# A change to a kernel

A Trainium2 kernel in raw Bass. Each change is traced through the code before it is run; then its result is given, and at the end why.

## The kernel

This version passes the check below. Parts that the changes do not touch are left out, as marked.

~~~python
from contextlib import ExitStack, contextmanager
import concourse.bass as bass
from concourse import mybir
ALU = mybir.AluOpType
ACT = mybir.ActivationFunctionType
AX = mybir.AxisListType
F32, F16, BF16, F8 = mybir.dt.float32, mybir.dt.float16, mybir.dt.bfloat16, mybir.dt.float8e4
I32, U8 = mybir.dt.int32, mybir.dt.uint8
P = 128
NODES, EDGES, D, HEADS = 6250, 100000, 96, 4
DH = D // HEADS
TILES = -(-NODES // P)
LAST = NODES - (TILES - 1) * P
GROUP = 2 * P
GROUPS = -(-NODES // GROUP)
WIDE = GROUPS * GROUP
PAIRS = (TILES + 1) // 2
BTILES = 2 * PAIRS
RUN = 36
CAP = P * RUN
SCAN = 125
COLS = EDGES // SCAN
CHUNK = 5
CHUNKS = GROUPS // CHUNK
AV = D + HEADS + 1
RING = 7
# ... lines 27 to 31 left out
EPS_LN, EPS_ATT, EPS_MSG = 1e-5, 1e-8, 1e-7
STEPS, ALPHA, BETA = 10, 0.1, 0.9
THETA = BETA ** STEPS + ALPHA * sum(BETA ** i for i in range(STEPS))
class Sig:
    def __init__(self, ctx, nc, name):
        self.sem = ctx.enter_context(nc.semaphore(name))
        self.count = 0
        self.frames = []
    def now(self, more=0):
        value = self.count + more
        for i, per in self.frames:
            if per:
                value = i * per + value
        return self, value
    def by(self, ins, n=1):
        ins.then_inc(self.sem, n)
        self.count += n
        return self.now()
def wait(eng, *tokens):
    for sig, value in tokens:
        if not isinstance(value, int) or value > 0:
            eng.wait_ge(sig.sem, value)
def settle(eng, spare):
    eng.sem_inc(spare.sem, 1)
class Net:
    def __init__(self, nc, ctx):
        self.nc = nc
        self.v, self.a, self.pe, self.pool, self.sp = nc.vector, nc.scalar, nc.tensor, nc.gpsimd, nc.sync
        self.sigs = []
        def sig(name):
            self.sigs.append((name, Sig(ctx, nc, name)))
            return self.sigs[-1][1]
        self.sv, self.sa, self.se, self.sg = sig("sv"), sig("sa"), sig("se"), sig("sg")
# ... lines 65 to 77 stand in the diff
    def buf(self, ctx, name, shape, dt):
        return ctx.enter_context(self.nc.sbuf_tensor(name, shape, dt))
    def bank(self, ctx, name, dt=F32):
        return ctx.enter_context(self.nc.psum_tensor(name, [P, 2048 // mybir.dt.size(dt)], dt))
    def V(self, ins):
        return self.sv.by(ins)
    def A(self, ins):
        return self.sa.by(ins)
    def E(self, ins):
        return self.se.by(ins)
    def G(self, ins):
        return self.sg.by(ins)
    def meet(self, *engines):
        own = [(self.v, self.sv), (self.a, self.sa), (self.pe, self.se), (self.pool, self.sg)]
        for e in engines:
            for _, s in own:
                wait(e, s.now())
    @contextmanager
    def loop(self, trips, **per):
        start = {n: s.count for n, s in self.sigs}
        if self.se.frames:
            for e in (self.v, self.a, self.pe, self.pool, self.sp):
                settle(e, self.spare)
        with self.nc.Fori(0, trips) as i:
            for n, s in self.sigs:
                s.frames.append((i, per.get(n, 0)))
            yield i
        found = {n: s.count - start[n] for n, s in self.sigs if s.count != start[n]}
        if found != per:
            raise ValueError(f"increments in one pass: {found}")
        for n, s in self.sigs:
            s.frames.pop()
            s.count = start[n] + trips * per.get(n, 0)
def over(ap, n):
    return ap.unsqueeze(2).to_broadcast([ap.shape[0], ap.shape[1], n])
def under(ap, n):
    return ap.unsqueeze(1).to_broadcast([ap.shape[0], n, ap.shape[1]])
def layernorm_relu(n, s):
    v, a = n.v, n.a
    m, var, rstd = s.col
    n.meet(v, a)
    t = n.V(v.tensor_reduce(m[:], s.X[:], AX.X, ALU.add))
    wait(v, t)
    t = n.V(v.tensor_scalar(m[:], m[:], 1.0 / D, None, ALU.mult))
    wait(v, t)
    t = n.V(v.tensor_tensor(s.H[:], s.X[:], over(m[:], D), ALU.subtract))
    wait(a, t)
    t = n.A(a.square(s.T, s.H[:]))
    wait(v, t)
    t = n.V(v.tensor_reduce(var[:], s.T, AX.X, ALU.add))
    wait(v, t)
    t = n.V(v.tensor_scalar(var[:], var[:], 1.0 / D, EPS_LN, ALU.mult, ALU.add))
    t = inv_sqrt(n, rstd, var, t)
    wait(v, t)
    return n.V(v.scalar_tensor_tensor(s.H[:], s.H[:], 0.0, over(rstd[:], D), ALU.max, ALU.mult))
def inv_sqrt(n, y, x, t):
    wait(n.a, t)
    t = n.A(n.a.sqrt(y[:], x[:]))
    wait(n.v, t)
    return n.V(n.v.reciprocal(y[:], y[:]))
def linear(n, s, name, src, w, cols, bias, finish, **per):
    a, pe, nc = n.a, n.pe, n.nc
    rows_in = D + 1 if bias else D
    n.meet(n.v, a, pe, n.pool)
    with ExitStack() as ctx:
        tr = [n.bank(ctx, f"{name}_tr{i}") for i in range(2)]
        mm = [n.bank(ctx, f"{name}_mm{i}") for i in range(4)]
        with n.loop(BODIES, **per) as i:
            n.meet(n.v, a, pe)
# ... lines 147 to 165 left out
def bucket_edges(n, s, src_in, dst_in):
    v, a, pe, pool, sp, nc = n.v, n.a, n.pe, n.pool, n.sp, n.nc
    with ExitStack() as ctx:
# ... lines 169 to 172 left out
        first = n.buf(ctx, "first", [1, GROUPS], I32)
# ... lines 174 to 182 left out
        bt = n.buf(ctx, "bt", [P, TILES, RUN], BF16)
# ... lines 184 to 191 left out
        sp.dma_start(dall[:], dst_in.rearrange("(p e) -> p e", p=SCAN)).then_inc(n.ld.sem, 16)
        n.ld.count += 16
        wait(v, n.ld.now())
        for g in range(GROUPS):
            t = n.V(v.tensor_scalar(junk[:], dall[:], float(g * GROUP), None, ALU.is_lt, ALU.add,
                                    accum_out=below[:, g:g + 1]))
# ... lines 198 to 203 left out
        t = n.V(v.tensor_copy(first[:], first_f[:]))
        wait(sp, t)
        for g in range(GROUPS):
            at = sp.value_load(first[0:1, g:g + 1], min_val=0, max_val=EDGES - CAP)
            for buf_, arr in ((es, src_in), (ed, dst_in)):
                sp.dma_start(buf_[:, g, :], arr[bass.ds(at, CAP)].rearrange("(p r) -> p r", p=P)).then_inc(n.ld.sem, 16)
        n.ld.count += 32 * GROUPS
        t = n.G(pool.iota(base[:], [[GROUP, GROUPS]], base=0, channel_multiplier=0,
# ... lines 212 to 216 left out
        wait(v, n.ld.now())
        t = n.V(v.tensor_tensor(dloc[:], ed[:], over(base[:], RUN), ALU.subtract))
        wait(v, t)
        t = n.V(v.tensor_scalar(valid[:], dloc[:], float(GROUP - 1), None, ALU.is_le))
        wait(v, t)
        t = n.V(v.scalar_tensor_tensor(valid[:], dloc[:], 0.0, valid[:], ALU.is_ge, ALU.mult))
        wait(v, t)
        n.V(v.tensor_scalar(dloc[:], dloc[:], 1.0, None, ALU.add))
        t = n.V(v.tensor_scalar(ti[:], es[:], P - 1, None, ALU.bitwise_and))
        wait(v, t)
        t = n.V(v.tensor_scalar(sloc[:], ti[:], 1.0, None, ALU.add))
# ... lines 228 to 230 left out
        t = n.V(v.scalar_tensor_tensor(tile1[:], ti[:], 1.0, valid[:], ALU.add, ALU.mult))
        number = s.count1[:, 0:TILES]
        flat = "p k r -> p (k r)"
        with n.loop(GROUPS, sv=5 + RUN, sg=2, se=1 + RUN, sa=1) as g:
            n.meet(v, a, pe, pool)
            t_b = n.V(v.tensor_tensor(bt[:], over(number, RUN), under(tile1[:, g, :], TILES), ALU.is_equal))
            wait(v, t_b)
            wait(pool, t_b)
            for i, val in enumerate((sloc, dloc)):
                t_vals = n.G(pool.tensor_tensor(vals[:, :, i, :], bt[:].rearrange("p k r -> p r k"),
                                                over(val[:, g, :], TILES), ALU.mult))
            t = n.V(v.tensor_tensor_scan(seen[:].rearrange(flat), keep[:].rearrange(flat), bt[:].rearrange(flat), 0.0,
                                         ALU.mult, ALU.add))
            wait(pe, t)
            t = n.E(pe.matmul(pp[:, 0:TILES], s.tri[:], seen[:, :, RUN - 1], start=True, stop=True))
            wait(v, t)
            t = n.V(v.tensor_tensor(prod[:], seen[:], over(pp[:, 0:TILES], RUN), ALU.add))
            wait(v, t)
            t = n.V(v.tensor_tensor(prod[:], prod[:], bt[:], ALU.mult))
            wait(v, t)
            t = n.V(v.tensor_reduce(rank[:], prod[:].rearrange("p k r -> p r k"), AX.X, ALU.add))
            wait(v, t)
            for r in range(RUN):
                t = n.V(v.tensor_scalar(onerank[:, r, :], s.count1[:, 0:P], rank[:, r:r + 1], None, ALU.is_equal))
                if r == 0:
                    wait(pe, t_vals)
                wait(pe, t)
                te = n.E(pe.matmul(po[:, 0:2 * TILES], onerank[:, r, :], vals[:, r, :, :].rearrange("p i k -> p (i k)"),
                                   start=r == 0, stop=r == RUN - 1))
            wait(a, te)
            n.A(a.activation(s.slots[:, :, 0:TILES, g],
                             po[:, 0:2 * TILES].rearrange("p (i k) -> p i k", i=2), ACT.Copy))
        n.meet(v, a, pe, pool)
        t = n.V(v.tensor_scalar(base[:], base[:], -1.0, None, ALU.add))
        wait(v, t)
        n.V(v.scalar_tensor_tensor(s.idx[:], s.slots[:, 1, :, :], 1.0,
                                   under(base[:], BTILES), ALU.max, ALU.add))
        t = n.V(v.tensor_scalar(s.slotmax[:], s.slots[:, 0, :, :].rearrange("p k g -> p (k g)"), 0.5, None,
                                ALU.is_gt, ALU.add, accum_out=s.full[:]))
        wait(pe, t)
        t = n.E(pe.matmul(pc[0:1, 0:1], s.ones[:, 0:1], s.full[:], start=True, stop=True))
# ... lines 272 to 471 stand in the diff
    if not panels:
        wait(sp, n.done.now())
    def body(i):
        used0, free0, done0 = n.used.now(), n.free.now(), n.done.now()
        for r in range(RING):
            if panels or r == RING - 1:
                wait(sp, (n.done, done0[1] + (r + 1) - RING))
            else:
                wait(sp, (n.used, used0[1] + (r + 1) - (RING - 1)))
            settle(sp, n.spare)
            slot = s.ring[:, r, :]
            if panels:
                src = mat[RING * i + r, :, 0:PANEL]
                n.ring[r].by(sp.dma_start(slot, src), 16)
            else:
                src = mat[r * RING:(r + 1) * RING, :, bass.ds(i * (RING * P), RING * P)].rearrange("t p e -> p t e")
                n.ring[r].by(sp.dma_start(slot.rearrange("p (t e) -> p t e", t=RING), src), 16)
        w8 = s.ring[:].bitcast(F8)
        if panels:
            for r in range(RING):
                wait(pe, n.ring[r].now(), (n.free, free0[1] + (r + 1) - RING))
                settle(pe, n.spare)
                w = w8[:, r, :].rearrange("p (k e) -> p k e", e=P)
                for k in range(TILES):
                    t = pe.matmul(ps[r][:, 0:cols], w[:, k, :], U[:, k, 0:cols], start=k == 0, stop=k == TILES - 1)
                t = n.done.by(t)
                finish(i, r, ps[r], t)
        else:
            ends = []
            for r in range(RING):
                wait(pe, n.ring[r].now())
                settle(pe, n.spare)
                w = w8[:, r, :].rearrange("p (t j e) -> p t j e", t=RING, j=RING)
                for q in range(RING):
                    for j in range(RING):
                        if r == 0 and q == 0:
                            wait(pe, (n.free, free0[1] + (j + 1) - RING))
                            settle(pe, n.spare)
                        t = pe.matmul(ps[j][:, 0:cols], w[:, q, j, :], U[:, r * RING + q, 0:cols],
                                      start=r == q == 0, stop=r == q == RING - 1)
                        if r == q == RING - 1:
                            ends.append(n.done.by(t))
                if r < RING - 1:
                    n.used.by(t)
# ... lines 516 to 518 left out
def split16(n, src, U, at, t):
    v, a = n.v, n.a
    hi = U[:, :, at:at + D]
    wait(a, t)
    t = n.A(a.activation(hi, src, ACT.Copy))
# ... lines 524 to 526 left out
    return n.A(a.activation(U[:, :, at + D:at + 2 * D], src, ACT.Copy, scale=LO))
def softmax_dense(n, s, ps):
    v, a = n.v, n.a
    t_h = layernorm_relu(n, s)
    with ExitStack() as ctx:
# ... lines 532 to 539 left out
        t = n.A(a.activation(s.T, s.H[:], ACT.Exp))
# ... lines 541 to 565 left out
        with n.loop(BODIES, used=RING - 1, free=RING, done=RING, sv=7 * RING, sa=RING,
                    **{f"ring{r}": 16 for r in range(RING)}) as i:
# ... lines 568 to 593 left out
def appnp_dense(n, s, ps):
# ... lines 595 to 597 left out
    with ExitStack() as ctx:
# ... lines 599 to 625 left out
        per = dict(free=RING, done=RING, sv=2 * RING, sa=4 * RING,
# ... lines 627 to 673 left out
        with n.loop(BODIES, sv=2 * RING, sa=RING, **ring_per) as i:
# ... lines 675 to 689 left out
        for part in range(3):
# ... lines 691 to 710 left out
        with n.loop(BODIES, sv=3 * RING, sa=RING, **ring_per) as i:
# ... lines 712 to 733 left out
def split_q_keep_kv(n, s, kvall, qf):
    def finish(i, j, p_, t):
        tile = bass.ds(RING * i + j, 1)
        v, a = n.v, n.a
        wait(v, t, n.sv.now())
# ... lines 739 to 741 left out
        for part in range(3):
# ... lines 743 to 750 left out
def gnn(nc, x_in, src_in, dst_in, qw, kw, vw, w1, b1, w31, b31, w32, b32, out):
    with ExitStack() as top:
        n = Net(nc, top)
        v, a, pe, pool, sp = n.v, n.a, n.pe, n.pool, n.sp
        s = Store()
        s.kv_d = nc.dram_tensor("kv_rows", [NODES, 2 * D], F32).ap()
        s.c_d = nc.dram_tensor("adjacency", [BTILES, P, WIDE], U8).ap()
        s.t_d = nc.dram_tensor("adjacency_t", [BTILES, P, WIDE], U8).ap()
        s.X = n.buf(top, "X", [P, TILES, D], F32)
        s.H = n.buf(top, "H", [P, TILES, D], F32)
        s.R = n.buf(top, "T", [P, BTILES, D], F32)
        s.T = s.R[:, 0:TILES, :]
        s.ident = n.buf(top, "ident", [P, P], F32)
        s.identb = n.buf(top, "identb", [P, P], BF16)
        s.count1 = n.buf(top, "count1", [P, GROUP], BF16)
        s.tri = n.buf(top, "tri", [P, P], BF16)
        s.ones = n.buf(top, "ones", [P, P], F32)
        s.odeg = n.buf(top, "odeg", [P, BTILES], F32)
        s.ideg = n.buf(top, "ideg", [P, TILES], F32)
        s.most = n.buf(top, "most_all", [P, 1], F32)
        s.full = n.buf(top, "full", [P, 1], F32)
        fits = n.buf(top, "fits", [1, 1], I32)
        s.filled = n.buf(top, "filled", [1, 1], F32)
        s.col = [n.buf(top, f"col{i}", [P, TILES], F32) for i in range(3)]
# ... lines 775 to 778 left out
        t = n.V(v.memset(s.X[:, TILES - 1, :], 0.0))
        for i, w in enumerate((qw, kw, vw)):
            sp.dma_start(wq[:, i * D:(i + 1) * D], w).then_inc(n.ld.sem, 16)
        for b_, w, bias in zip(wl, (w1, w31, w32), (b1, b31, b32)):
            sp.dma_start(b_[0:D, :], w).then_inc(n.ld.sem, 16)
            sp.dma_start(b_[D:D + 1, :], bias.rearrange("(a n) -> a n", a=1)).then_inc(n.ld.sem, 16)
        sp.dma_start(s.X[:, 0:TILES - 1, :],
                     x_in[0:NODES - LAST, :].rearrange("(k p) f -> p k f", p=P)).then_inc(n.ld.sem, 16)
        wait(sp, t)
        sp.dma_start(s.X[0:LAST, TILES - 1, :], x_in[NODES - LAST:NODES, :]).then_inc(n.ld.sem, 16)
        n.ld.count += 16 * 11
        t_loaded = n.ld.now()
        n.G(pool.memset(s.ones[:], 1.0))
        n.G(pool.memset(s.ident[:], 0.0))
        t = n.G(pool.iota(s.count1[:], [[1, GROUP]], base=1, channel_multiplier=0,
                          allow_small_or_imprecise_dtypes=True))
        wait(pool, t)
        n.G(pool.affine_select(out=s.ident[:], in_=s.ident[:], compare_op=ALU.not_equal, fill=1.0, base=0,
                               pattern=[[-1, P]], channel_multiplier=1))
        t_const = n.G(pool.affine_select(out=s.tri[:], in_=s.ones[:], compare_op=ALU.is_gt, fill=0.0, base=0,
                                         pattern=[[1, P]], channel_multiplier=-1))
        wait(v, t_const, t_loaded)
        n.V(v.tensor_copy(s.identb[:], s.ident[:]))
        n.V(v.memset(s.aT[D:D + 1, :], 1.0))
        wait(pe, t_const, t_loaded)
        wait(a, t_loaded)
        layernorm_relu(n, s)
        with ExitStack() as ctx:
            s.q3 = n.buf(ctx, "q3", [P, BTILES, 3, D], BF16)
            s.slots = n.buf(ctx, "slots", [P, 2, BTILES, GROUPS], F32)
            s.idx = n.buf(ctx, "idx", [P, BTILES, GROUPS], I32)
            s.slotmax = n.buf(ctx, "slotmax", [P, BTILES * GROUPS], BF16)
            n.V(v.memset(s.q3[:, TILES:BTILES, :, :], 0.0))
            n.V(v.memset(s.slots[:, :, TILES:BTILES, :], 0.0))
            with ExitStack() as c2:
                kvall = n.buf(c2, "kvall", [P, TILES, 2 * D], F32)
                qf = n.buf(c2, "qf", [P, D], F32)
                linear(n, s, "qkv", s.H, wq, 3 * D, False, split_q_keep_kv(n, s, kvall, qf),
                       sv=7 * RING, sa=3, se=2 * RING)
                wait(sp, n.sv.now())
                sp.dma_start(s.kv_d[0:NODES - LAST, :].rearrange("(k p) f -> p k f", p=P),
                             kvall[:, 0:TILES - 1, :]).then_inc(n.ld.sem, 16)
                sp.dma_start(s.kv_d[NODES - LAST:NODES, :], kvall[0:LAST, TILES - 1, :]).then_inc(n.ld.sem, 16)
                n.ld.count += 32
# ... lines 823 to 829 stand in the diff
            wait(pe, n.sv.now())
            t = n.E(pe.matmul(pf[0:1, 0:P], s.most[:], s.ident[:], start=True, stop=True))
            wait(v, t)
            t = n.V(v.tensor_reduce(high[:], pf[0:1, 0:P], AX.X, ALU.max))
            wait(v, t)
            t = n.V(v.tensor_scalar(high[:], high[:], EXACT, None, ALU.is_le))
            wait(v, t)
            t = n.V(v.tensor_scalar(s.filled[:], s.filled[:], float(EDGES), None, ALU.is_equal))
            wait(v, t)
            t = n.V(v.tensor_tensor(fits[:], s.filled[:], high[:], ALU.mult))
            for e in (v, a, pe, pool, sp):
                wait(e, t)
            dense = nc.values_load(fits[0:1, 0:1], min_val=0, max_val=1)
            n.meet(v, a, pe, pool, sp)
        before = [sig.count for _, sig in n.sigs]
        with nc.If(dense > 0):
            dense_layers(n, s, wl, out)
        for (_, sig), count in zip(n.sigs, before):
            sig.count = count
        with nc.Else():
            edge_layers(n, s, wq, wl, src_in, dst_in, out)
def add_attention(n, s):
    t = n.V(n.v.tensor_tensor(s.X[:], s.X[:], s.H[:], ALU.add))
    wait(n.v, t)
    n.V(n.v.tensor_tensor(s.X[:], s.X[:], s.T, ALU.add))
def store_x(n, s, out):
    wait(n.sp, n.sv.now())
    n.sp.dma_start(out[0:NODES - LAST, :].rearrange("(k p) f -> p k f", p=P),
                   s.X[:, 0:TILES - 1, :]).then_inc(n.ld.sem, 16)
    n.sp.dma_start(out[NODES - LAST:NODES, :], s.X[0:LAST, TILES - 1, :]).then_inc(n.ld.sem, 16)
    n.ld.count += 32
    wait(n.sp, n.ld.now())
def dense_layers(n, s, wl, out):
    add_attention(n, s)
    with ExitStack() as ctx:
        s.ring = n.buf(ctx, "ring", [P, RING, PANEL], U8)
        with ExitStack() as banks:
            ps = [n.bank(banks, f"sum1_{j}") for j in range(RING)]
            softmax_dense(n, s, ps)
        linear(n, s, "l1", s.T, wl[0], D, True, add_to_x(n, s), sv=RING, sa=3, se=2 * RING)
        with ExitStack() as banks:
            ps = [n.bank(banks, f"sum2_{j}") for j in range(RING)]
            appnp_dense(n, s, ps)
            gcn_dense(n, s, ps)
        linear(n, s, "l3a", s.T, wl[1], D, True, relu_to_h(n, s), sa=3 + RING, se=2 * RING)
        with ExitStack() as banks:
            ps = [n.bank(banks, f"sum3_{j}") for j in range(RING)]
            gcn_second_dense(n, s, ps)
        linear(n, s, "l3b", s.T, wl[2], D, True, relu_add_to_x(n, s), sv=RING, sa=3, se=2 * RING)
    store_x(n, s, out)
class Edges:
    def __init__(self, n, s, ctx, src_in, dst_in):
        self.n, self.s = n, s
        self.src = n.buf(ctx, "e_src", [SCAN, COLS], I32)
        self.dst = n.buf(ctx, "e_dst", [SCAN, COLS], I32)
        self.ix = n.buf(ctx, "e_ix", [SCAN, 2], I32)
        self.rel = n.buf(ctx, "e_rel", [SCAN, 1], F32)
        self.hot = n.buf(ctx, "e_hot", [SCAN, P], F32)
        self.count0 = n.buf(ctx, "e_count0", [SCAN, P], F32)
        self.row = n.buf(ctx, "e_row", [SCAN, 3 * D], F32)
        self.msg = n.buf(ctx, "e_msg", [SCAN, 2 * D + 1], F32)
        self.sc = n.buf(ctx, "e_sc", [SCAN, HEADS], F32)
        self.acc = n.buf(ctx, "e_acc", [P, TILES, 2 * D + 1], F32)
        self.ps = n.bank(ctx, "e_ps")
        self.m_d = n.nc.dram_tensor("e_pairs", [TILES * P, 2 * D + 1], F32).ap()
        self.u_d = n.nc.dram_tensor("e_rows", [TILES * P, D], F32).ap()
        for b, arr in ((self.src, src_in), (self.dst, dst_in)):
            n.sp.dma_start(b[:], arr.rearrange("(p e) -> p e", p=SCAN)).then_inc(n.ld.sem, 16)
        n.ld.count += 32
        n.V(n.v.tensor_scalar(self.count0[:], s.count1[0:SCAN, 0:P], 1.0, None, ALU.subtract))
        wait(n.v, n.ld.now())
        wait(n.pool, n.ld.now())
    def publish(self, table, rows):
        n = self.n
        n.meet(n.sp)
        n.sp.dma_start(table.rearrange("(k p) f -> p k f", p=P), rows).then_inc(n.ld.sem, 16)
        n.ld.count += 16
        for e in (n.v, n.a, n.pool):
            wait(e, n.ld.now())
    def sum(self, loads, key, width, message=None, **per):
# ... lines 910 to 914 left out
        per = {"sv": per.get("sv", 0) + 1 + 3 * TILES, "sa": per.get("sa", 0), "se": TILES,
               "sg": len(loads), "kv0": 16 * len(loads)}
        with n.loop(COLS, **{k: c for k, c in per.items() if c}) as e:
# ... lines 918 to 925 left out
            wait(v, n.kv[0].now())
            wait(a, n.kv[0].now())
            wait(pe, n.kv[0].now())
            if message is not None:
                message()
            with n.loop(TILES, sv=3, se=1) as b:
# ... lines 932 to 938 left out
                part = acc[:, bass.ds(b, 1), :].rearrange("p a d -> p (a d)")
                n.V(v.tensor_tensor(part, part, self.ps[:, 0:width], ALU.add))
        n.meet(v, a, pe, pool)
def edge_layers(n, s, wq, wl, src_in, dst_in, out):
    v, a, nc = n.v, n.a, n.nc
    with ExitStack() as ctx:
# ... lines 945 to 951 left out
        n.sp.dma_start(q_d.rearrange("(k p) f -> p k f", p=P), qkv[:]).then_inc(n.ld.sem, 16)
        n.ld.count += 16
        for e in (v, a, n.sp, n.pool):
            wait(e, n.ld.now())
    with ExitStack() as ctx:
        E = Edges(n, s, ctx, src_in, dst_in)
        E.q_d = q_d
        kv = n.buf(ctx, "e_kv", [SCAN, 3 * D], F32)
        wide = n.buf(ctx, "e_wide", [P, TILES, 2 * D + 1], F32)
# ... lines 961 to 1008 left out
        with n.loop(STEPS, sv=1 + COLS * (1 + 3 * TILES) + 2, se=COLS * TILES, sg=COLS, kv0=16 * COLS, ld=16):
# ... lines 1010 to 1018 left out
        for name, w, finish, per in (("e_l3a", wl[1], relu_to_h, dict(sa=3 + RING)),
                                     ("e_l3b", wl[2], relu_add_to_x, dict(sv=RING, sa=3))):
# ... lines 1021 to 1032 left out
def kernel(**inputs):
# ... lines 1034 to 1038 left out
    for name in _INS:
        arr = np.ascontiguousarray(inputs[name])
        arrays[f"in_{name}_dram"] = arr
        args.append(nc.dram_tensor(f"in_{name}_dram", arr.shape, mybir.dt.from_np(arr.dtype), kind="ExternalInput").ap())
    for i, (shape, dtype) in enumerate(_OUTS):
        args.append(nc.dram_tensor(f"out_{i}_dram", shape, mybir.dt.from_np(np.dtype(dtype)), kind="ExternalOutput").ap())
# ... lines 1045 to 1047 left out
~~~

## The check

Each version is built for the chip and then run in the instruction-level simulator with its race detector on. The run must end, and the outputs must be finite and agree with the reference within bounds. A version can fail by a data race, a semaphore race, a deadlock, NaN or inf, wrong values, a read of memory that it has not written, or a refusal by the build. The simulator fills memory that was never written with NaN and refuses most reads of bytes that still belong to an earlier tile.

## Change 1, to the kernel above

~~~diff
--- before.py
+++ after.py
@@ -65,13 +65,12 @@
         self.ld = sig("ld")
         self.kv = [sig("kv0"), sig("kv1")]
         self.row = sig("row")
-        self.stored = sig("stored")
         self.spare = Sig(ctx, nc, "spare")
         self.used = sig("used")
         self.free = sig("free")
         self.done = sig("done")
         self.ring = [sig(f"ring{r}") for r in range(RING)]
-        for s, start in ((self.se, 1), (self.stored, 1), (self.used, RING - 1), (self.free, RING),
+        for s, start in ((self.se, 1), (self.used, RING - 1), (self.free, RING),
                          (self.done, RING)):
             self.pe.sem_inc(s.sem, start)
             s.count = start
@@ -272,200 +271,227 @@
         wait(v, t)
         n.V(v.tensor_copy(s.filled[:], pc[0:1, 0:1]))
         n.meet(v, a, pe, pool)
-def attention_and_adjacency(n, s):
-    v, a, pe, pool, sp = n.v, n.a, n.pe, n.pool, n.sp
-    with ExitStack() as ctx:
-        ix = [n.buf(ctx, f"ix{i}", [P, GROUPS], I32) for i in range(2)]
-        sd = [n.buf(ctx, f"sd{i}", [P, 2, GROUPS], F32) for i in range(2)]
-        q3 = [n.buf(ctx, f"q3_{i}", [P, 3, D], BF16) for i in range(2)]
-        kv = [n.buf(ctx, f"kv_{i}", [P, GROUPS, 2 * D], F32) for i in range(2)]
-        row = [n.buf(ctx, f"row_{i}", [P, WIDE], F8) for i in range(2)]
-        col = [n.buf(ctx, f"col_{i}", [P, 2 * GROUPS, P], F8) for i in range(2)]
-        hs = [n.buf(ctx, f"hs{i}", [P, CHUNK, P], BF16) for i in range(2)]
-        hd = [n.buf(ctx, f"hd{i}", [P, CHUNK, GROUP], BF16) for i in range(2)]
-        hsT = [n.buf(ctx, f"hsT{i}", [P, CHUNK, P], BF16) for i in range(2)]
-        hs32 = [n.buf(ctx, f"hs32_{i}", [P, CHUNK, P], F32) for i in range(3)]
-        qk = [n.buf(ctx, f"qk{i}", [P, CHUNK * D], F32) for i in range(2)]
-        sc = [n.buf(ctx, f"sc{i}", [P, CHUNK * HEADS], F32) for i in range(2)]
-        wv = [n.buf(ctx, f"wv{i}", [P, CHUNK, AV], F32) for i in range(2)]
-        rden = n.buf(ctx, "rden", [P, HEADS], F32)
-        most = n.buf(ctx, "most", [P, 2 * (GROUPS // 2 + 1)], F32)
-        pt = n.bank(ctx, "pt", BF16)
-        pq = [n.bank(ctx, f"pq{i}") for i in range(2)]
-        pr = n.bank(ctx, "pr")
-        pa = [n.bank(ctx, f"pa{i}") for i in range(4)]
-        units = GROUPS // 2 + 1
-        n.meet(v, a, pe, pool)
-        for i in range(2):
-            n.V(v.memset(wv[i][:, :, AV - 1:AV], 1.0))
-        n.V(v.memset(most[:], 0.0))
-        n.V(v.memset(s.most[:], 0.0))
-        n.meet(v, a, pe, pool)
-        PER = dict(sv=178, sa=58, se=220, sg=2, kv0=16 * GROUPS, kv1=16 * GROUPS, row=64, stored=1)
-        with n.loop(PAIRS, **PER) as i:
-            n.meet(v, a, pe)
-            t_kvread = [None, None]
-            end_row, end_col, q_in, sd_in = [None, None], [None, None], [None, None], [None, None]
-            wait(v, n.stored.now())
-            wait(a, n.stored.now())
-            kv_here = [n.kv[b].now(16 * GROUPS) for b in range(2)]
-            for b in range(2):
-                sd_in[b] = n.V(v.tensor_copy(sd[b][:], s.slots[:, :, 2 * i + b, :]))
-                q_in[b] = n.A(a.activation(q3[b][:], s.q3[:, 2 * i + b, :, :], ACT.Copy))
-            onehot, turned, summed, queried, evacuated = {}, {}, {}, {}, {}
-            stepq, exped, weighted, adj_read = {}, {}, {}, {}
-            n_ch = 2 * CHUNKS
-            unit = 0
-            pa_free = [None] * 4
-            for c in range(n_ch + 3):
-                if c < n_ch:
-                    b, k = c // CHUNKS, c % 2
-                    if c in (0, CHUNKS):
-                        wait(v, sd_in[b])
-                    if c >= 2:
-                        wait(v, turned[c - 2], adj_read[c - 2], summed32[c - 2])
-                    else:
-                        summed32 = {} if c == 0 else summed32
-                    for g in range(CHUNK):
-                        at = (c % CHUNKS) * CHUNK + g
-                        n.V(v.tensor_scalar(hs[k][:, g, :], s.count1[:, 0:P], sd[b][:, 0, at:at + 1], None, ALU.is_equal))
-                        t = n.V(v.tensor_scalar(hd[k][:, g, :], s.count1[:], sd[b][:, 1, at:at + 1], None, ALU.is_equal))
-                    onehot[c] = t
-                if c < n_ch:
-                    wait(pe, onehot[c])
-                    if c >= 1:
-                        wait(pe, q_turned[c - 1])
-                    for g in range(CHUNK):
-                        t = n.E(pe.transpose(pt[:, g * P:(g + 1) * P], hs[k][:, g, :], s.identb[:]))
-                    turned[c] = t
-                    if c == 0:
-                        q_turned = {}
-                    wait(a, t)
-                    q_turned[c] = n.A(a.activation(hsT[k][:].rearrange("p g e -> p (g e)"), pt[:, 0:CHUNK * P], ACT.Copy))
-                    if c >= 3:
-                        wait(a, summed[c - 3])
-                    summed32[c] = n.A(a.activation(hs32[c % 3][:], hs[k][:], ACT.Copy))
-                    jobs = []
-                    for g in range(CHUNK):
-                        at = (c % CHUNKS) * CHUNK + g
-                        half = at % 2
-                        if half == 0:
-                            units_here = (unit % 4, (unit + 1) % 4)
-                            unit += 2
-                        for which in range(2):
-                            pbank = units_here[which]
-                            if half == 0 and pa_free[pbank] is not None:
-                                wait(pe, pa_free[pbank])
-                            if which == 0:
-                                t = n.E(pe.matmul(pa[pbank][:, half * GROUP:(half + 1) * GROUP], hs[k][:, g, :],
-                                                  hd[k][:, g, :], start=True, stop=True))
-                            else:
-                                for m in range(2):
-                                    t = n.E(pe.matmul(pa[pbank][:, half * GROUP + m * P:half * GROUP + (m + 1) * P],
-                                                      hd[k][:, g, m * P:(m + 1) * P], hs[k][:, g, :],
-                                                      start=True, stop=True))
-                            if half == 1 or at == GROUPS - 1:
-                                jobs.append((which, at - half, half + 1, pbank, t, b))
-                                pa_free[pbank] = None
-                                held = jobs[-1]
-                                width = held[2] * GROUP
-                                if which == 0:
-                                    wait(v, t)
-                                    settle(v, n.spare)
-                                    o = row[b][:, held[1] * GROUP:held[1] * GROUP + width]
-                                    u = (held[1] // 2) + b * units
-                                    pa_free[pbank] = n.V(v.tensor_scalar(o, pa[pbank][:, 0:width], 0.0, None, ALU.add,
-                                                                         ALU.max, accum_out=most[:, u:u + 1],
-                                                                         saturate=False))
-                                    end_row[b] = pa_free[pbank]
-                                else:
-                                    wait(a, t)
-                                    settle(a, n.spare)
-                                    o = col[b][:, 2 * held[1]:2 * held[1] + width // P, :].rearrange("p m e -> p (m e)")
-                                    pa_free[pbank] = n.A(a.activation(o, pa[pbank][:, 0:width], ACT.Copy, saturate=False))
-                                    end_col[b] = pa_free[pbank]
-                    adj_read[c] = t
-                if 1 <= c <= n_ch:
-                    e = c - 1
-                    b, k = e // CHUNKS, e % 2
-                    if e in (0, CHUNKS):
-                        wait(pe, q_in[b])
-                    wait(pe, q_turned[e])
-                    if e >= 2:
-                        wait(pe, stepq[e - 2])
-                    for g in range(CHUNK):
-                        for part in range(3):
-                            t = pe.matmul(pq[k][:, g * D:(g + 1) * D], hsT[k][:, g, :], q3[b][:, part, :],
-                                          start=part == 0, stop=part == 2)
-                    queried[e] = n.E(t)
-                    if e in (0, CHUNKS):
-                        wait(v, kv_here[b])
-                    wait(v, queried[e])
-                    g0 = (e % CHUNKS) * CHUNK
-                    t = n.V(v.tensor_tensor(qk[k][:].rearrange("p (g d) -> p g d", d=D),
-                                            pq[k][:, 0:CHUNK * D].rearrange("p (g d) -> p g d", d=D),
-                                            kv[b][:, g0:g0 + CHUNK, 0:D], ALU.mult))
-                    stepq[e] = t
-                    wait(v, t)
-                    t = n.V(v.tensor_reduce(sc[k][:], qk[k][:].rearrange("p (h d) -> p h d", d=DH), AX.X, ALU.add))
-                    wait(v, t)
-                    t = n.V(v.tensor_scalar(sc[k][:], sc[k][:], 10.0, -10.0, ALU.min, ALU.max))
-                    wait(a, t)
-                    if e >= 2:
-                        wait(a, summed[e - 2])
-                    exped[e] = n.A(a.activation(wv[k][:, :, D:D + HEADS], sc[k][:].rearrange("p (g h) -> p g h", h=HEADS),
-                                                ACT.Exp))
-                if 2 <= c <= n_ch + 1:
-                    e = c - 2
-                    b, k = e // CHUNKS, e % 2
-                    g0 = (e % CHUNKS) * CHUNK
-                    wait(v, exped[e])
-                    t = n.V(v.tensor_tensor(
-                        wv[k][:, :, 0:D].rearrange("p g (h d) -> p g h d", d=DH),
-                        kv[b][:, g0:g0 + CHUNK, D:2 * D].rearrange("p g (h d) -> p g h d", d=DH),
-                        wv[k][:, :, D:D + HEADS].unsqueeze(3).to_broadcast([P, CHUNK, HEADS, DH]), ALU.mult))
-                    t_kvread[b] = t
-                    wait(pe, t)
-                    if e == CHUNKS:
-                        wait(pe, pr_read)
-                    for g in range(CHUNK):
-                        first, last = g0 + g == 0, g0 + g == GROUPS - 1
-                        t = pe.matmul(pr[:, 0:AV], hs32[e % 3][:, g, :], wv[k][:, g, :], start=first, stop=last)
-                    summed[e] = n.E(t)
-                    if e % CHUNKS == CHUNKS - 1:
-                        wait(v, summed[e], n.sv.now())
-                        t = n.V(v.tensor_scalar(rden[:], pr[:, D:D + HEADS], EPS_ATT, None, ALU.add))
-                        wait(v, t)
-                        t = n.V(v.reciprocal(rden[:], rden[:]))
-                        wait(v, t)
-                        n.V(v.tensor_tensor(s.R[:, 2 * i + b, :].rearrange("p (h d) -> p h d", d=DH),
-                                            pr[:, 0:D].rearrange("p (h d) -> p h d", d=DH), over(rden[:], DH), ALU.mult))
-                        pr_read = n.V(v.tensor_copy(s.odeg[:, bass.ds(2 * i + b, 1)], pr[:, AV - 1:AV]))
-            wait(v, n.sv.now())
-            t = n.V(v.tensor_reduce(rden[:, 0:1], most[:], AX.X, ALU.max))
-            wait(v, t)
-            n.V(v.tensor_tensor(s.most[:], s.most[:], rden[:, 0:1], ALU.max))
-            for b in range(2):
-                for t in (end_row[b], end_col[b]):
-                    wait(sp, t)
-                    settle(sp, n.spare)
-                n.row.by(sp.dma_start(s.c_d[2 * i + b, :, :], row[b][:].bitcast(U8)), 16)
-                n.row.by(sp.dma_start(s.t_d[2 * i + b, :, :], col[b][:].bitcast(U8).rearrange("p m e -> p (m e)")), 16)
-            wait(sp, n.row.now())
-            sp.sem_inc(n.stored.sem, 1)
-            n.stored.count += 1
-            for b in range(2):
-                sig, value = t_kvread[b]
-                wait(pool, (sig, value - PER["sv"]))
-                t = n.G(pool.tensor_copy(ix[b][:], s.idx[:, 2 * i + b, :]))
-                wait(pool, t)
-                settle(pool, n.spare)
-                for g in range(GROUPS):
-                    n.kv[b].by(pool.indirect_dma_start(kv[b][:, g, :], None, s.kv_d,
-                                                       bass.IndirectOffsetOnAxis(ap=ix[b][:, g:g + 1], axis=0)), 16)
-        n.meet(v, a, pe, pool, sp)
-        for e in (v, a, pe, pool, sp):
-            wait(e, n.row.now())
+def attention_and_adjacency(n, s, ctx):
+    nc, v, a, pe, pool, sp = n.nc, n.v, n.a, n.pe, n.pool, n.sp
+    CP = 2 * CHUNKS
+    UP = GROUPS // 2 + 1
+    HOT32 = 5
+    class Stage:
+        def __init__(self, name, per):
+            self.sem, self.per = ctx.enter_context(nc.semaphore(name)), per
+            pe.sem_inc(self.sem, per)
+        def at(self, pair, e):
+            return self, pair * self.per + (e + 1 + self.per)
+        def by(self, ins):
+            ins.then_inc(self.sem, 1)
+    hot, turned, copied, wide = (Stage(f"at_{x}", CP) for x in ("hot", "turned", "copied", "wide"))
+    queried, scored, clipped, exped = (Stage(f"at_{x}", CP) for x in ("queried", "scored", "clipped", "exped"))
+    weighted, summed = Stage("at_weighted", CP), Stage("at_summed", CP)
+    q_in, normed, stored = Stage("at_q_in", 2), Stage("at_normed", 2), Stage("at_stored", 2)
+    built_c, built_t, out_c, out_t = (Stage(f"at_{x}", 2 * UP) for x in ("built_c", "built_t", "out_c", "out_t"))
+    ix = [n.buf(ctx, f"ix{i}", [P, GROUPS], I32) for i in range(2)]
+    sd = [n.buf(ctx, f"sd{i}", [P, 2, GROUPS], F32) for i in range(2)]
+    q3 = [n.buf(ctx, f"q3_{i}", [P, 3, D], BF16) for i in range(2)]
+    kv = [n.buf(ctx, f"kv_{i}", [P, GROUPS, 2 * D], F32) for i in range(2)]
+    row = [n.buf(ctx, f"row_{i}", [P, WIDE], F8) for i in range(2)]
+    col = [n.buf(ctx, f"col_{i}", [P, 2 * GROUPS, P], F8) for i in range(2)]
+    hs = [n.buf(ctx, f"hs{i}", [P, CHUNK, P], BF16) for i in range(2)]
+    hd = [n.buf(ctx, f"hd{i}", [P, CHUNK, GROUP], BF16) for i in range(2)]
+    hsT = [n.buf(ctx, f"hsT{i}", [P, CHUNK, P], BF16) for i in range(2)]
+    hs32 = [n.buf(ctx, f"hs32_{i}", [P, CHUNK, P], F32) for i in range(HOT32)]
+    qk = [n.buf(ctx, f"qk{i}", [P, CHUNK * D], F32) for i in range(2)]
+    sc = [n.buf(ctx, f"sc{i}", [P, CHUNK * HEADS], F32) for i in range(2)]
+    wv = [n.buf(ctx, f"wv{i}", [P, CHUNK, AV], F32) for i in range(2)]
+    rden = [n.buf(ctx, f"rden{i}", [P, HEADS], F32) for i in range(2)]
+    most = n.buf(ctx, "most", [P, 2 * UP], F32)
+    pt = n.bank(ctx, "pt", BF16)
+    pq = [n.bank(ctx, f"pq{i}") for i in range(2)]
+    pr = n.bank(ctx, "pr")
+    pa = [n.bank(ctx, f"pa{i}") for i in range(4)]
+    def gather(X, b):
+        wait(pool, weighted.at(X, CHUNKS * (b + 1) - 1 - CP))
+        t = n.G(pool.tensor_copy(ix[b][:], s.idx[:, 2 * X + b, :]))
+        wait(pool, t)
+        settle(pool, n.spare)
+        for g in range(GROUPS):
+            pool.indirect_dma_start(kv[b][:, g, :], None, s.kv_d, bass.IndirectOffsetOnAxis(
+                ap=ix[b][:, g:g + 1], axis=0)).then_inc(n.kv[b].sem, 16)
+    def store(X, b):
+        for t in (out_c.at(X, UP * (b + 1) - 1), out_t.at(X, UP * (b + 1) - 1)):
+            wait(sp, t)
+            settle(sp, n.spare)
+        sp.dma_start(s.c_d[2 * X + b, :, :], row[b][:].bitcast(U8)).then_inc(n.row.sem, 16)
+        sp.dma_start(s.t_d[2 * X + b, :, :], col[b][:].bitcast(U8).rearrange("p m e -> p (m e)")).then_inc(n.row.sem, 16)
+        wait(sp, (n.row, X * 64 + 32 * (b + 1)))
+        sp.sem_inc(stored.sem, 1)
+    def units(e):
+        g1 = (e % CHUNKS + 1) * CHUNK
+        return [(g // 2 + UP * (e // CHUNKS), g - g % 2, g % 2 + 1)
+                for g in range(g1 - CHUNK, g1) if g % 2 == 1 or g == GROUPS - 1]
+    def one_hots(X, e):
+        b, k, g0 = e // CHUNKS, e % 2, (e % CHUNKS) * CHUNK
+        if g0 == 0:
+            wait(v, hot.at(X, e - 1))
+            t = n.V(v.tensor_copy(sd[b][:], s.slots[:, :, 2 * X + b, :]))
+            wait(v, t)
+        wait(v, queried.at(X, e - 2), wide.at(X, e - 2))
+        for g in range(CHUNK):
+            v.tensor_scalar(hs[k][:, g, :], s.count1[:, 0:P], sd[b][:, 0, g0 + g:g0 + g + 1], None, ALU.is_equal)
+            t = v.tensor_scalar(hd[k][:, g, :], s.count1[:], sd[b][:, 1, g0 + g:g0 + g + 1], None, ALU.is_equal)
+        hot.by(t)
+    def turn(X, e):
+        wait(pe, hot.at(X, e), copied.at(X, e - 1))
+        for g in range(CHUNK):
+            t = pe.transpose(pt[:, g * P:(g + 1) * P], hs[e % 2][:, g, :], s.identb[:])
+        turned.by(t)
+    def copy_turned(X, e):
+        wait(a, turned.at(X, e), queried.at(X, e - 2))
+        copied.by(a.activation(hsT[e % 2][:].rearrange("p g e -> p (g e)"), pt[:, 0:CHUNK * P], ACT.Copy))
+    def copy_wide(X, e):
+        wait(a, hot.at(X, e), summed.at(X, e - HOT32))
+        wide.by(a.activation(hs32[e % HOT32][:], hs[e % 2][:], ACT.Copy))
+    def copy_q(X, b):
+        wait(a, queried.at(X, CHUNKS * (b + 1) - 1 - CP))
+        q_in.by(a.activation(q3[b][:], s.q3[:, 2 * X + b, :, :], ACT.Copy))
+    def query(X, e):
+        b, k = e // CHUNKS, e % 2
+        wait(pe, copied.at(X, e), scored.at(X, e - 2))
+        if e % CHUNKS == 0:
+            wait(pe, q_in.at(X, b))
+        for g in range(CHUNK):
+            for part in range(3):
+                t = pe.matmul(pq[k][:, g * D:(g + 1) * D], hsT[k][:, g, :], q3[b][:, part, :],
+                              start=part == 0, stop=part == 2)
+        queried.by(t)
+    def build(X, e):
+        k, b, g0 = e % 2, e // CHUNKS, (e % CHUNKS) * CHUNK
+        for g in range(CHUNK):
+            at = g0 + g
+            u, half = at // 2 + UP * b, at % 2
+            last = half == 1 or at == GROUPS - 1
+            bc, bt = pa[2 * (u % 2)], pa[2 * (u % 2) + 1]
+            if half == 0:
+                wait(pe, out_c.at(X, u - 2), out_t.at(X, u - 2))
+            t = pe.matmul(bc[:, half * GROUP:(half + 1) * GROUP], hs[k][:, g, :], hd[k][:, g, :], start=True, stop=True)
+            if last:
+                built_c.by(t)
+            for m in range(2):
+                t = pe.matmul(bt[:, half * GROUP + m * P:half * GROUP + (m + 1) * P],
+                              hd[k][:, g, m * P:(m + 1) * P], hs[k][:, g, :], start=True, stop=True)
+            if last:
+                built_t.by(t)
+    def evacuate_c(X, e):
+        b = e // CHUNKS
+        if e % CHUNKS == 0:
+            wait(v, stored.at(X, b - 2))
+        for u, g, count in units(e):
+            wait(v, built_c.at(X, u), out_c.at(X, u - 1))
+            settle(v, n.spare)
+            out_c.by(v.tensor_scalar(row[b][:, g * GROUP:(g + count) * GROUP], pa[2 * (u % 2)][:, 0:count * GROUP],
+                                     0.0, most[:, u:u + 1], ALU.add, ALU.max, accum_out=most[:, u:u + 1],
+                                     saturate=False))
+    def evacuate_t(X, e):
+        b = e // CHUNKS
+        if e % CHUNKS == 0:
+            wait(a, stored.at(X, b - 2))
+        for u, g, count in units(e):
+            wait(a, built_t.at(X, u))
+            settle(a, n.spare)
+            out_t.by(a.activation(col[b][:, 2 * g:2 * (g + count), :].rearrange("p m e -> p (m e)"),
+                                  pa[2 * (u % 2) + 1][:, 0:count * GROUP], ACT.Copy, saturate=False))
+    def score(X, e):
+        b, k, g0 = e // CHUNKS, e % 2, (e % CHUNKS) * CHUNK
+        if g0 == 0:
+            wait(v, (n.kv[b], X * (16 * GROUPS) + 16 * GROUPS))
+        wait(v, queried.at(X, e), clipped.at(X, e - 2), exped.at(X, e - 2))
+        scored.by(v.tensor_tensor(qk[k][:].rearrange("p (g d) -> p g d", d=D),
+                                  pq[k][:, 0:CHUNK * D].rearrange("p (g d) -> p g d", d=D),
+                                  kv[b][:, g0:g0 + CHUNK, 0:D], ALU.mult))
+        wait(v, scored.at(X, e))
+        t = n.V(v.tensor_reduce(sc[k][:], qk[k][:].rearrange("p (h d) -> p h d", d=DH), AX.X, ALU.add))
+        wait(v, t)
+        clipped.by(v.tensor_scalar(sc[k][:], sc[k][:], 10.0, -10.0, ALU.min, ALU.max))
+    def exponent(X, e):
+        k = e % 2
+        wait(a, clipped.at(X, e), summed.at(X, e - 2))
+        exped.by(a.activation(wv[k][:, :, D:D + HEADS], sc[k][:].rearrange("p (g h) -> p g h", h=HEADS), ACT.Exp))
+    def weigh(X, e):
+        b, k, g0 = e // CHUNKS, e % 2, (e % CHUNKS) * CHUNK
+        wait(v, exped.at(X, e))
+        weighted.by(v.tensor_tensor(
+            wv[k][:, :, 0:D].rearrange("p g (h d) -> p g h d", d=DH),
+            kv[b][:, g0:g0 + CHUNK, D:2 * D].rearrange("p g (h d) -> p g h d", d=DH),
+            wv[k][:, :, D:D + HEADS].unsqueeze(3).to_broadcast([P, CHUNK, HEADS, DH]), ALU.mult))
+    def total(X, e):
+        b, k, g0 = e // CHUNKS, e % 2, (e % CHUNKS) * CHUNK
+        wait(pe, weighted.at(X, e), wide.at(X, e))
+        if g0 == 0:
+            wait(pe, normed.at(X, b - 1))
+        for g in range(CHUNK):
+            t = pe.matmul(pr[:, 0:AV], hs32[e % HOT32][:, g, :], wv[k][:, g, :],
+                          start=g0 + g == 0, stop=g0 + g == GROUPS - 1)
+        summed.by(t)
+    def normalize(X, e):
+        b = e // CHUNKS
+        wait(v, summed.at(X, e), normed.at(X, b - 2))
+        t = n.V(v.tensor_scalar(rden[b][:], pr[:, D:D + HEADS], EPS_ATT, None, ALU.add))
+        wait(v, t)
+        t = n.V(v.reciprocal(rden[b][:], rden[b][:]))
+        wait(v, t)
+        n.V(v.tensor_tensor(s.R[:, 2 * X + b, :].rearrange("p (h d) -> p h d", d=DH),
+                            pr[:, 0:D].rearrange("p (h d) -> p h d", d=DH), over(rden[b][:], DH), ALU.mult))
+        wait(v, n.sv.now())
+        normed.by(v.tensor_copy(s.odeg[:, bass.ds(2 * X + b, 1)], pr[:, AV - 1:AV]))
+    def step(X, c, first=False):
+        def behind(stages, lag):
+            e = c - lag
+            if e < 0 and not first:
+                for f in stages:
+                    f(X - 1, e + CP)
+            elif 0 <= e < CP:
+                for f in stages:
+                    f(X, e)
+        behind([one_hots], 0)
+        behind([evacuate_c, evacuate_t], 1)
+        if (c - 4) % CP in (CHUNKS - 1, CP - 1):
+            behind([normalize], 4)
+        if c % CP in (0, CHUNKS - 2) and c < CP:
+            copy_q(X, int(c > 0))
+        behind([turn, copy_turned], 0)
+        behind([query], 1)
+        behind([build], 0)
+        behind([score, exponent], 2)
+        behind([copy_wide], 0)
+        behind([weigh, total], 3)
+        if c % CHUNKS == 0:
+            behind([lambda x, e: store(x, e // CHUNKS)], 1)
+    n.meet(v, a, pe, pool)
+    for i in range(2):
+        n.V(v.memset(wv[i][:, :, AV - 1:AV], 1.0))
+    n.V(v.memset(most[:], 0.0))
+    n.meet(v, a, pe, pool)
+    LAG = 4
+    for b in range(2):
+        gather(0, b)
+    for c in range(LAG):
+        step(0, c, first=True)
+    with n.loop(PAIRS - 1, sv=18, sg=2) as i:
+        for b in range(2):
+            gather(i + 1, b)
+        for c in range(LAG, CP):
+            step(i, c, first=True)
+        for c in range(LAG):
+            step(i + 1, c)
+    for c in range(LAG, CP + LAG):
+        step(PAIRS - 1, c, first=True)
+    n.row.count += 64 * PAIRS
+    for sig in n.kv:
+        sig.count += 16 * GROUPS * PAIRS
+    n.meet(v, a, pe, pool, sp)
+    for e in (v, a, pe, pool, sp):
+        wait(e, (n.row, 64 * PAIRS), normed.at(PAIRS - 1, 1), out_t.at(PAIRS - 1, 2 * UP - 1))
+    t = n.V(v.tensor_reduce(s.most[:], most[:], AX.X, ALU.max))
+    n.meet(v, a, pe, pool, sp)
 def aggregate(n, s, ps, panels, U, cols, finish):
     pe, sp = n.pe, n.sp
     mat = s.t_d if panels else s.c_d
@@ -823,7 +849,7 @@
                 for e in (v, pool, sp, a):
                     wait(e, n.ld.now())
             bucket_edges(n, s, src_in, dst_in)
-            attention_and_adjacency(n, s)
+            attention_and_adjacency(n, s, ctx)
         with ExitStack() as ctx:
             pf = n.bank(ctx, "pf")
             high = n.buf(ctx, "high", [1, 1], F32)
~~~

### Trace

1. Hunks in order.
- Net: `self.stored` and its start value go away.
- `attention_and_adjacency` takes the caller's `ctx`. It gets 17 private semaphores (`Stage`), each started by `pe.sem_inc(self.sem, per)`. `hs32` goes from 3 to 5 buffers and `rden` from 1 to 2.
- `most` becomes persistent per unit, and its evacuation gains a second scalar. The memset of `s.most` becomes one final reduce.
- The body becomes lagged stages: 4 prologue steps, a loop of PAIRS-1 = 24 trips with `sv=18, sg=2`, and an epilogue of 10 steps.
- The call site passes `ctx`.

2. Constants: TILES 49, GROUPS 25, PAIRS 25, CHUNKS 5, CP 10, UP 13. PSUM: pt 1, pq 2, pr 1, pa 4 make 8 banks. `pf` comes after this `ctx` has closed, so it fits. `n.stored` has no printed user left.

3. Does the loop meet its own count check? sv: `one_hots` 1 per half = 2, `score` 1 x 10 = 10, `normalize` 3 x 2 = 6, total 18. sg: two `gather` calls with one `n.G` each, total 2. The other increments are raw and do not touch `count`. Both agree with `found != per`.

4. Does each stage see every e once? In the loop, c=4..9 with X=i gives lag 3 e=1..6. Then c=0..3 with X=i+1 gives (X-1, 7), (X-1, 8), (X-1, 9), (X, 0). The prologue gave (0,0) at c=3, and the epilogue c=4..13 ends at lag 3 e=9 (c=12). `normalize` runs at c=8 (e=4) and at c=13, which is c=3 of the next pair (e=9). `store` runs at c=5 (e=4) and c=10 or 0 (e=9). `copy_q` runs at c=0 and c=3 and is barred at c=10 and 13 by `c < CP`. Each appears exactly once.

5. Start values. `hot.at(0,-1)` = 10, given by PE. V passes that before its first `hot.by`. `stored.at(0,-2)` = 1 and `stored.at(1,-2)` = 3, which is 2 plus the first store. A may increment `q_in` before PE adds its 2, since A waits only for `queried` >= 5. The one waiter is PE with `q_in` >= 3, after its own increment, and 3 needs both parts. No wait can be met by the wrong increment.

6. One-hot buffers. `hs[k]` and `hd[k]` are rewritten after `queried.at(X, e - 2), wide.at(X, e - 2)`. PE order is turn(c), query(c-1), build(c), total(c-3), so query(e-2) comes after build(e-2). Matmuls complete in program order, so transposes and builds have finished reading. `sd[b]` waits for `hot.at(X, e - 1)`, then `wait(v, t)`. Ordered.

7. Transposed path. pt: turn waits `copied.at(X, e - 1)`. hsT: the copy waits queried(e-2). pq[k]: query waits scored(e-2). q3[b]: `copy_q` waits for the previous pair's last query of that half. hs32: `summed.at(X, e - HOT32)` with 10 % 5 = 0, so the slot matches across pairs.

8. Adjacency banks. e=0 holds u0, u1 and half of u2; e=1 finishes u2, then u3, u4; e=4 ends in u12 with one group; the second half starts at u13. `units(1)` gives (2,4,2), (3,6,2), (4,8,2); `units(4)` ends (12,24,1). There are 26 units per pair, so parity carries over. Build waits for `out_c` and `out_t` of u-2 at half 0, so no engine reads a bank under a PE write.

9. Can build deadlock on evacuation one step later? build(0) needs out(u0) before u2. V reaches `evacuate_c(0)` after one_hots(1), which waits only on start values. A reaches `evacuate_t(0)` after copy_turned(0) and copy_wide(0). In the middle, V at step c waits for queried(c-2), issued by PE in step c-1 before build(c-1). A's exponent(c-2) needs score(c-2) on V, whose queried(c-2) is from PE step c-1. build(c-1) needs both evacuations of step c, and both stand first. `normalize` at step c waits for summed(c-4), after build(c-1), and stands behind evacuate_c(c-1). No cycle.

10. Attention tail. `score` waits for clipped(e-2) (qk read) and exped(e-2) (sc read). wv[k]: the exponent waits for summed(e-2), and weigh waits for exped(e). pr: total(5) waits for `normed.at(X, 0)`, issued on V at step 8 before weigh(5); total(0) of the next pair waits for the step-3 normalize, also issued first. `rden[b]` is guarded by normed(b-2).

11. Gathers. `weighted.at(i+1, 4-10)` = 10i+15, the end of pair i's weigh(4). V had waited for the full kv count, so the old indirect DMAs have landed and `ix[b]` may be overwritten. Score waits for 400(X+1), and gather X+1 cannot add before that wait has passed. gather(i+1,1) waits for weigh(i,9), at step 2 of the same body, after score(i+1,0), which needs only gather(i+1,0). Progress holds. Absolute row and kv values need zero at entry; no printed line before increments them.

12. Stores. SP waits for out_c and out_t at 13(b+1)-1, starts two DMAs, waits for 64X+32(b+1), the full total, then raises `stored`. Rows are rewritten after that.

13. SBUF, bytes per partition. Top: X 18816, H 18816, R 19200, small tensors about 3050, weights about 2300 if fp32, `aT` declared in left-out lines, perhaps 3584: about 65800 without what else the left-out lines declare. Attention: ix 200, sd 400, q3 1152, kv 38400, row and col 25600, hs 2560, hd 5120, hsT 2560, hs32 12800, qk 3840, sc 160, wv 4040, rden 32, most 104 = 96968. The sum is about 209100, other left-out lines apart, against about 212800 usable. It fits, with unseen lines as a small risk.

14. The new operand: `0.0, most[:, u:u + 1], ALU.add, ALU.max, accum_out=most[:, u:u + 1]`. Is the scalar the seed of the running maximum, or an elementwise maximum on the output? With None, op1 is the reduction. As a seed, `most` keeps the maximum over pairs. Elementwise, `row` would become max(count, earlier maximum) and the adjacency would be wrong from pair 1. The Trainium skill does not say, though its DVE page allows a [P,1] pointer scalar. The memset to 0.0 and the persistent slots fit the seed reading. Same-engine reads are covered by `out_c.at(X, u - 1)`; the final reduce is covered by row 64*25, since the last store waited for out_c.

15. End. V, A, PE, Pool and SP wait for row, normed(24,1) and out_t(24,25), which imply all earlier stages. `s.most` is written before PE reads it, behind `wait(pe, n.sv.now())`.

16. Weighing: no race, cycle or missing write was found. The riskiest new access is the `most` operand; its ordering is closed by `wait(v, built_c.at(X, u), out_c.at(X, u - 1))`, and its meaning stays the main doubt (wrong values), with space second. The forecast is a pass.

Verdict before the run: it passes the check (chance of passing: 73 in 100).

### Result

The version passed the check.

## Why change 1 passed

A near version deadlocked:

~~~text
DeadlockException: Deadlock detected!
simulate(): machine quiescent with 5 timeline(s) still parked — deadlock:
  Core 0: PE waits for DVE, DVE waits for PE.
  The program has branches, so an instruction said to be still to come may never run.
  Core 0: PE is stuck at I-2720 (EventSemaphore, just before kernel.py:375): at_out_c (Sem134) is 44 and must be >= 45. DVE I-2185 (TensorScalarPtr, kernel.py:390) adds 1 on each pass of its loop, and DVE is stuck in that loop at I-2769; 44 more instructions would add to it.
[cut]
~~~

From that version to this one:

~~~diff
--- before.py
+++ after.py
@@ -453,7 +453,7 @@
                     f(X, e)
         behind([one_hots], 0)
+        behind([evacuate_c, evacuate_t], 1)
         if (c - 4) % CP in (CHUNKS - 1, CP - 1):
             behind([normalize], 4)
-        behind([evacuate_c, evacuate_t], 1)
         if c % CP in (0, CHUNKS - 2) and c < CP:
             copy_q(X, int(c > 0))
~~~

The place most easily broken is DVE's order inside `step`. PE at step c runs query(c-1), build(c), total(c-3), so the `summed` of e=c-4 comes from PE's step c-1, after build(c-1). `normalize` at step c waits for that `summed`. build(c-1) in turn may need units it has just filled to be evacuated, and DVE does that in evacuate_c(c-1) at step c. `behind([evacuate_c, evacuate_t], 1)` therefore has to stand before `behind([normalize], 4)`.

The near version had them the other way round. Its message reads `at_out_c (Sem134) is 44 and must be >= 45`. Counting from the start value of 26, 44 means 18 evacuations, u=0 to 17, all through e=6. From `out_c.at(X, u - 2)`, 45 is u=20 with X=0, which build(7) opens at group 14. u=18, filled earlier in build(7), is evacuated by evacuate_c(7) at step 8. There the near DVE order put it behind normalize(4), which needs total(4), behind build(7) on PE. The printed part of the message names the PE wait and the PE/DVE cycle; it does not say what DVE waits for, so that part is read from the code.

The rule comes from the code and the message: each engine's program is in order, so no wait may stand ahead of the work its producer needs.

The trace in hindsight. The forecast was right. Step 9 decided it: `normalize` "waits for summed(c-4), after build(c-1), and stands behind evacuate_c(c-1)" is exactly the order that the near version broke. Its argument was general; it did not run step 8 with u=18 and u=20. 

Step 13 guessed the size of `aT` and the weights, declared in left-out lines; the result settles that the build finds space. Step 14 guessed the meaning of the second scalar with `accum_out`; the pass speaks against the elementwise reading, since values agreed; it does not show that the maximum is carried from pair to pair, because `s.most` is only compared with `EXACT` to choose the branch. What the chip does with it is not run. Step 11 assumed zero `row` and `kv` counts at entry, partly over left-out lines; the pass agrees.

To carry over. When hand-pipelined stages share in-order engines, take each wait at step c, find where its producer was issued, and check that everything that producer's engine needs first stands ahead of that wait. Include buffers that one stage both fills and reuses, as `build` does with its `pa` banks.
